# A change to a kernel

A Trainium2 kernel in raw Bass. Each change is traced through the code before it is run; then its result is given, and at the end why.

## The inputs

From the reference program:

~~~python
kernel_name = 'mk_adaln_d1_jaxref_r8_ff96c9'
~~~

The reference program's inputs, by name, type and shape:

~~~text
L0_attn_x: float32 [16, 256, 128]
L0_attn_w_q: float32 [128, 128]
L0_attn_w_k: float32 [128, 128]
L0_attn_w_v: float32 [128, 128]
L0_attn_w_o: float32 [128, 128]
L0_ffn_k0: bool [256, 512]
L0_ffn_k1: bool [512, 512]
L0_ffn_k2: bool [512, 128]
L0_ffn_s0: float32 []
L0_ffn_s1: float32 []
L0_ffn_s2: float32 []
L0_c: float32 [16, 128]
L0_wmod: float32 [128, 768]
~~~

## The kernel

This version passes the check below. Parts that the changes do not touch are left out, as marked.

~~~python
import concourse.bass as bass
from concourse import mybir
from contextlib import ExitStack
import numpy as np
BATCHES, SEQ, EMB, HEADS = 16, 256, 128, 16
HEAD_DIM = EMB // HEADS
HIDDEN = 512
LANES = 128
TILES = SEQ // LANES
PARTS = 3
PRODUCTS = [(0, 0), (0, 1), (0, 2), (1, 0), (1, 1), (2, 0)]
STACK = len(PRODUCTS) * HEAD_DIM
SCORE_ROWS = STACK + PARTS
MCOLS = PARTS * HEADS
RING = 4
QUAD = 4
EPS = 1e-5
TWO_BF16_ONES = float(np.array([0x3F803F80], np.uint32).view(np.float32)[0])
GROUP = 4
# ... lines 20 to 27 stand in the diff
    def __init__(self, turn, k):
        self.turn, self.k = turn, k
        self.slot, self.pair = k % RING, k % 2
        self.known = k if isinstance(turn, int) else None
    def plus(self, d):
        return Batch(self.turn, self.k + d)
    def exists(self):
        return self.known is None or 0 <= self.known < BATCHES
    def number(self):
        return self.turn * RING + self.k
    def count(self, each, extra):
        return self.turn * (RING * each) + (self.k * each + extra)
    def in_slot(self, each):
        return self.turn * each + (self.k // RING + 1) * each
    def capped(self, ahead):
        n = self.count(1, ahead)
        return min(n, BATCHES) if isinstance(n, int) else n
def wait(engine, sem, value):
    if not isinstance(value, int) or value > 0:
        engine.wait_ge(sem, value)
def adaln_block(nc: bass.Bass, x, wq, wk, wv, wo, rope, eye, c_t, wmod, k0, k1, k2, scales, out):
    f32, f32r, bf16, u8 = mybir.dt.float32, mybir.dt.float32r, mybir.dt.bfloat16, mybir.dt.uint8
    ALU, ACT, AX = mybir.AluOpType, mybir.ActivationFunctionType, mybir.AxisListType
    x_v = x.rearrange("b (p t) e -> p b t e", t=TILES)
    out_v = out.rearrange("b (p t) e -> p b t e", t=TILES)
    ctx = ExitStack()
    with ctx:
        def sb(name, shape, dt=f32):
            return ctx.enter_context(nc.sbuf_tensor(name, shape, dt))
        def ps(name, shape):
            return ctx.enter_context(nc.psum_tensor(name, shape, f32))
        def sem(name):
            return ctx.enter_context(nc.semaphore(name))
        X = sb("X", [LANES, BATCHES, TILES, EMB])
        WQ = sb("WQ", [EMB, 2, EMB])
        WK = sb("WK", [EMB, 2, EMB])
        WV = sb("WV", [EMB, EMB])
        WO = sb("WO", [EMB, EMB])
        ROPE = sb("ROPE", [LANES, 2, 2 * SEQ])
        EYE = sb("EYE", [LANES, LANES])
        EYEB = sb("EYEB", [LANES, LANES], bf16)
        CT = sb("CT", [EMB, BATCHES])
        SILU = sb("SILU", [EMB, 3, BATCHES])
        WMOD = sb("WMOD", [EMB, 6 * EMB])
        MOD = sb("MOD", [EMB, 6, BATCHES])
        GATE = sb("GATE", [EMB, 4, 2, BATCHES])
# ... lines 74 to 77 left out
        BN = sb("BN", [LANES, TILES, 6])
        MEANVAR = sb("MEANVAR", [LANES, 2, TILES, 2])
        CONST = sb("CONST", [LANES, 3, GROUP])
        LN = sb("LN", [LANES, 4, TILES])
        XH = sb("XH", [LANES, TILES, EMB])
        HT = sb("HT", [EMB, SEQ])
# ... lines 84 to 86 left out
        QKP = [sb(f"QKP{n}", [LANES, 2, PARTS, SEQ], bf16) for n in range(2)]
        ST = [sb(f"ST{r}", [LANES, HEADS // 2, 2, SEQ], bf16) for r in range(RING)]
        VS = [sb(f"VS{r}", [LANES, TILES, HEADS, 32]) for r in range(RING)]
        NMAX = sb("NMAX", [LANES, 2, TILES, 2, HEADS // 2])
        NREST = sb("NREST", [LANES, TILES, 2, HEADS // 2])
        NPART = sb("NPART", [LANES, TILES, LANES], bf16)
        MROW = sb("MROW", [MCOLS, SEQ], bf16)
        PT = sb("PT", [LANES, 2 * QUAD, TILES, SEQ])
        OTS = sb("OTS", [LANES, HEADS // QUAD, SEQ])
# ... lines 96 to 102 stand in the diff
        W0 = sb("W0", [EMB, HIDDEN], f32r)
        W1 = sb("W1", [LANES, BLOCKS, HIDDEN], f32r)
        W2 = sb("W2", [LANES, BLOCKS, EMB], f32r)
        FBN = sb("FBN", [LANES, GROUP, 6])
        FMV = sb("FMV", [LANES, GROUP, 2])
        FLN = sb("FLN", [LANES, 4, GROUP])
        FXH = sb("FXH", [LANES, GROUP, EMB])
        FH = sb("FH", [EMB, 2, SEQ])
        WDIFF = sb("WDIFF", [EMB, HIDDEN])
        FHHI = sb("FHHI", [EMB, 2 * SEQ], f32r)
        FHLO = sb("FHLO", [EMB, 2 * SEQ], f32r)
        HI = [sb(f"HI{n}", [LANES, BLOCKS, GROUP * LANES], f32r) for n in range(2)]
        LO = [sb(f"LO{n}", [LANES, BLOCKS, GROUP * LANES], f32r) for n in range(2)]
        FY = sb("FY", [EMB, 2, SEQ])
        OUT = sb("OUT", [LANES, GROUP, EMB])
        S1 = [ps(f"S1{n}", [LANES, TILES, SEQ]) for n in range(3)]
        S2 = [ps(f"S2{n}", [LANES, TILES, SEQ]) for n in range(2)]
# ... lines 120 to 125 stand in the diff
        x_loaded = [sem(f"x_loaded{n}") for n in range(5)]
        eye_loaded, wqk_loaded, wv_loaded, wo_loaded = sem("eye_loaded"), sem("wqk_loaded"), sem("wv_loaded"), sem("wo_loaded")
        gates_loaded, rope_loaded = sem("gates_loaded"), sem("rope_loaded")
        mod_loaded = sem("mod_loaded")
        ffn_loaded = sem("ffn_loaded")
        npart_set = sem("npart_set")
        ones_set, row_ones_set, eyeb_set = sem("ones_set"), sem("row_ones_set"), sem("eyeb_set")
        c_exp, silu_step, mod_ready, mod_step = sem("c_exp"), sem("silu_step"), sem("mod_ready"), sem("mod_step")
        bn_ready, stats_ready, ln_step, ln_ready = sem("bn_ready"), sem("stats_ready"), sem("ln_step"), sem("ln_ready")
        xhat_ready, xT_ready, hT_ready = sem("xhat_ready"), sem("xT_ready"), sem("hT_ready")
        q_ready, k_ready, v_ready, v_copied = sem("q_ready"), sem("k_ready"), sem("v_ready"), sem("v_copied")
        turned_q, turned_k, sum_ready = sem("turned_q"), sem("turned_k"), sem("sum_ready")
        part1, rest_ready, part2, part3 = sem("part1"), sem("rest_ready"), sem("part2"), sem("part3")
        stack_ready = [sem(f"stack_ready{n}") for n in range(RING)]
        mrows_ready = [sem(f"mrows_ready{n}") for n in range(RING)]
        s1_ready, max_ready, mpart_step, mparts_ready = sem("s1_ready"), sem("max_ready"), sem("mpart_step"), sem("mparts_ready")
# ... lines 142 to 149 stand in the diff
        sign_step, wdiff_ready = sem("sign_step"), sem("wdiff_ready")
        block_ready, hi_ready, lo_ready = sem("block_ready"), sem("hi_ready"), sem("lo_ready")
        y_ready, y_gated, y_back, out_ready, out_stored = (sem("y_ready"), sem("y_gated"), sem("y_back"),
                                                           sem("out_ready"), sem("out_stored"))
        STACK_DMAS = 2 * len(PRODUCTS)
        X_CHUNKS = [0, 1, 2, 4, 8, 16]
        def s1_bank(h):
            return 1 if h == HEADS - 1 else h % 3
# ... lines 158 to 163 stand in the diff
            return PA
        def x_chunk(b):
            return max(n for n in range(5) if X_CHUNKS[n] <= b)
        def layer_bank(g, layer, f):
            if layer == 0:
                f = (1, 2, 0, 1)[f] if isinstance(g, int) and g == 0 else (4, 0, 1, 2)[f]
            return FBANKS[f][:, :, :].rearrange("p a t -> p (a t)")
        block = ctx.enter_context(nc.Block())
        @block.sync
        def _(sp):
# ... lines 174 to 177 left out
            sp.dma_start(WMOD[:, 0:2 * EMB], wmod[:, 0:2 * EMB]).then_inc(mod_loaded, 16)
            sp.dma_start(EYE[:, :], eye).then_inc(eye_loaded, 16)
# ... lines 180 to 184 left out
            sp.dma_start(WMOD[:, 2 * EMB:6 * EMB], wmod[:, 2 * EMB:6 * EMB]).then_inc(gates_loaded, 16)
            sp.dma_start(SCALE[:, :], scales.to_broadcast([LANES, 3])).then_inc(gates_loaded, 16)
            load_x(2)
            sp.dma_start(WO[:, :], wo).then_inc(wo_loaded, 16)
# ... lines 189 to 193 left out
            def stack(b, parts, last):
                wait(sp, parts, b.count(1, 1))
                if b.known is not None and b.known < RING and last == 0:
                    sp.wait_ge(row_ones_set, b.known + 1)
                for j, (qp, kp) in enumerate(PRODUCTS):
                    for half in range(2 if max(qp, kp) == last else 0):
# ... lines 200 to 202 left out
            def max_rows(b):
                wait(sp, mT_copied, b.count(1, 1))
# ... lines 205 to 208 left out
            def whole_stack(b):
                for last, parts in enumerate((part1, part2, part3)):
                    stack(b, parts, last)
            def iteration(b):
                if b.plus(1).exists():
                    max_rows(b.plus(1))
                if b.plus(3).exists():
                    whole_stack(b.plus(3))
# ... lines 217 to 222 left out
            iteration(Batch(0, 0))
            with sp.Fori(0, 3) as turn:
                for j in range(RING):
                    iteration(Batch(turn, 1 + j))
            for b in range(13, BATCHES):
                iteration(Batch(0, b))
            for g in range(GROUPS):
                sp.wait_ge(out_ready, g + 1)
                sp.dma_start(out_v[:, 2 * g:2 * g + 2, :, :], OUT[:, :, :]).then_inc(out_stored, 16)
# ... lines 232 to 237 stand in the diff
                pool.memset(VS[r][:, :, :, HEAD_DIM + 1:32], 0.0)
                pool.memset(VS[r][:, :, :, HEAD_DIM:HEAD_DIM + 1], 1.0).then_inc(ones_set, 1)
            def layer_norm(b):
                wait(pool, stats_ready, b.count(1, 1))
                wait(pool, xhat_ready, b.count(1, 0))
                mv = MEANVAR[:, b.pair]
                pool.tensor_tensor(LN[:, 0, :], mv[:, :, 1], CONST[:, 1, 0:TILES], ALU.add).then_inc(ln_step, 1)
                pool.tensor_tensor(LN[:, 2, :], mv[:, :, 0], CONST[:, 2, 0:TILES], ALU.mult).then_inc(ln_step, 1)
                wait(pool, ln_step, b.count(3, 1))
                pool.tensor_tensor(LN[:, 1, :], LN[:, 0, :], CONST[:, 0, 0:TILES], ALU.pow).then_inc(ln_step, 1)
                wait(pool, ln_step, b.count(3, 3))
                pool.tensor_tensor(LN[:, 3, :], LN[:, 2, :], LN[:, 1, :], ALU.mult).then_inc(ln_ready, 1)
# ... lines 250 to 262 left out
                                   ALU.subtract).then_inc(part3, 1)
            def first_part(b):
                if b.k > 1 or b.known is None:
                    before = b.plus(-2)
                    wait(pool, stack_ready[before.slot], before.in_slot(16 * STACK_DMAS))
                wait(pool, s2_ready, b.count(HEADS, -(RING - 1) * HEADS))
                pool.tensor_tensor(QKP[b.pair][:, :, 0, :], TURNED[:, :, 0:SEQ], TURNED[:, :, SEQ:2 * SEQ],
                                   ALU.add).then_inc(part1, 1)
# ... lines 271 to 279 stand in the diff
            row_ones(0)
            pool.wait_ge(row_ones_set, 1)
            layer_norm(Batch(0, 0))
            row_ones(1)
            layer_norm(Batch(0, 1))
            constants(0)
            pool.memset(NPART[:, :, :], 0.0).then_inc(npart_set, 1)
            constants(1)
            for n in range(2):
                pool.wait_ge(turned_k, n + 1)
                first_part(Batch(0, n))
                pool.wait_ge(sum_ready, n + 1)
                pool.wait_ge(part1, n + 1)
                second_part(Batch(0, n))
                if n == 0:
                    layer_norm(Batch(0, 2))
# ... lines 296 to 301 stand in the diff
            with pool.Fori(0, 3) as turn:
                for j in range(RING):
                    iteration(Batch(turn, 1 + j))
            pool.wait_ge(ffn_loaded, 48)
            pool.wait_ge(sign_step, 5)
            pool.tensor_scalar(W1[:, :, :], U1[:, :, :], SIGN2[:, 0, 1:2], SIGN2[:, 1, 1:2],
                               ALU.mult, ALU.add).then_inc(fw_ready, 1)
            pool.tensor_scalar(W2[:, :, :], U2[:, :, :], 2.0, -1.0, ALU.mult, ALU.add).then_inc(fw_ready, 1)
            def f_norm(g):
                pool.wait_ge(f_stats, g + 1)
                if not isinstance(g, int) or g > 0:
                    pool.wait_ge(f_xhat, g)
                pool.tensor_tensor(FLN[:, 0, :], FMV[:, :, 1], CONST[:, 1, :], ALU.add).then_inc(f_ln_step, 1)
                pool.wait_ge(f_ln_step, g * 3 + 1)
                pool.tensor_tensor(FLN[:, 1, :], FLN[:, 0, :], CONST[:, 0, :], ALU.pow).then_inc(f_ln_step, 1)
                pool.wait_ge(f_ln_step, g * 3 + 2)
                pool.tensor_tensor(FLN[:, 2, :], FMV[:, :, 0], FLN[:, 1, :], ALU.mult).then_inc(f_ln_step, 1)
                pool.wait_ge(f_ln_step, g * 3 + 3)
                pool.tensor_tensor(FLN[:, 3, :], FLN[:, 2, :], CONST[:, 2, :], ALU.mult).then_inc(f_ln, 1)
            def h_low(g):
# ... lines 322 to 330 stand in the diff
        @block.scalar
        def _(act):
            act.wait_ge(mod_loaded, 32)
            act.activation(SILU[:, 0, :], CT[:, :], ACT.Exp, scale=-1.0).then_inc(c_exp, 1)
            def normalise(b):
                wait(act, ln_ready, b.count(1, 1))
                wait(act, xT_ready, b.count(1, 0))
                for t in range(TILES):
                    ins = act.activation(XH[:, t, :], X[:, at(b), t, :], ACT.Identity,
                                         bias=LN[:, 3, t:t + 1], scale=LN[:, 1, t:t + 1])
                ins.then_inc(xhat_ready, 1)
            def at(b):
                return b.known if b.known is not None else bass.ds(b.number(), 1)
            def col(tile, j, b):
                n = b.number() if b.known is None else b.known
                return tile[:, j, bass.ds(n, 1)] if b.known is None else tile[:, j, n:n + 1]
            def modulate(b):
                wait(act, xT_ready, b.count(1, 1))
                if b.known == 0:
                    act.wait_ge(mod_step, 2)
                act.activation(HT[:, :], PA[:, 0:SEQ], ACT.Identity, bias=col(MOD, 0, b),
                               scale=col(MOD, 1, b)).then_inc(hT_ready, 1)
            def copy_v(b):
                wait(act, v_ready, b.count(1, 1))
                wait(act, pv_ready, b.count(4, -4 * (RING - 1)))
                if b.known is not None and b.known < RING:
                    act.wait_ge(ones_set, b.known + 1)
                act.activation(VS[b.slot][:, :, :, 0:HEAD_DIM],
                               projection_bank(b, "v")[:, 0:SEQ].rearrange("p (t h d) -> p t h d", t=TILES, h=HEADS),
                               ACT.Copy).then_inc(v_copied, 1)
            def exps(b, h):
                wait(act, s2_ready, b.count(HEADS, h + 1))
                if h % QUAD == 0:
                    wait(act, pv_ready, b.count(4, h // QUAD - 1))
                act.activation(PT[:, h % (2 * QUAD), :, :], S2[h % 2][:, :, :], ACT.Exp).then_inc(exp_ready, 1)
            def copy_ot(b, half):
                wait(act, pv_ready, b.count(4, 2 * half + 2))
                wait(act, y_turned, b.count(2, 0))
                act.activation(OTS[:, 2 * half:2 * half + 2, :], OT[:, :, :],
                               ACT.Copy).then_inc(ot_copied, 1)
            def copy_yt(b):
                wait(act, yT_ready, b.count(1, 1))
                wait(act, o_ready, b.count(1, 0))
                act.activation(YT[:, :], PB[:, 0:SEQ], ACT.Copy).then_inc(yT_copied, 1)
            def copy_mt(b):
                wait(act, mT_ready, b.count(1, 1))
                if b.k > 0 or b.known is None:
# ... lines 378 to 389 stand in the diff
                    if b.exists():
                        exps(b, h)
                    if tail.exists():
                        if h == ACT_AT["copy_ot1"]:
# ... lines 394 to 401 stand in the diff
                        if h == ACT_AT["modulate"]:
                            modulate(prep)
                        if h == ACT_AT["copy_v"]:
                            copy_v(prep)
                    if b.exists() and h == ACT_AT["copy_ot0"]:
                        copy_ot(b, 0)
                    if b.known == BATCHES - 1 and h == FIRST_AT["turn"]:
                        f_mod(0)
                    if b.plus(1).exists() and h == ACT_AT["copy_mt"]:
                        copy_mt(b.plus(1))
            normalise(Batch(0, 0))
            for n in range(3):
                modulate(Batch(0, n))
                if n < 2:
# ... lines 416 to 421 stand in the diff
                    iteration(Batch(turn, 1 + j))
            for b in range(13, BATCHES - 1):
                iteration(Batch(0, b))
            def f_mod(g):
                act.wait_ge(f_xT, g + 1)
                if not isinstance(g, int) or g > 0:
                    act.wait_ge(f_hlo, g)
                for u in range(2):
                    n = g * 2 + u
                    c = slice(n, n + 1) if isinstance(g, int) else bass.ds(n, 1)
                    ins = act.activation(FH[:, u, :], PA[:, u * SEQ:(u + 1) * SEQ], ACT.Identity,
                                         bias=MOD[:, 3, c], scale=MOD[:, 4, c])
# ... lines 434 to 437 left out
            def f_gate(g):
# ... lines 439 to 441 left out
                for u in range(2):
                    n = g * 2 + u
                    c = slice(n, n + 1) if isinstance(g, int) else bass.ds(n, 1)
                    ins = act.activation(FY[:, u, :], PB[:, u * SEQ:(u + 1) * SEQ], ACT.Identity,
                                         scale=MOD[:, 5, c])
# ... lines 447 to 455 left out
                    for kb in range(BLOCKS):
                        f_relu(g + 1, 0, kb)
                f_gate(g)
            last = Batch(0, BATCHES - 1)
            iteration(last)
            copy_ot(last, 1)
            f_mod(1)
            f_relu(0, 1, 0)
# ... lines 464 to 470 stand in the diff
            f_gate(0)
            with act.Fori(1, GROUPS - 1) as g:
                f_group(g, True)
            f_group(GROUPS - 1, False)
        @block.vector
        def _(dve):
            def at(b):
                return b.known if b.known is not None else bass.ds(b.number(), 1)
            def statistics(b):
                if b.known is not None and b.known < 4:
                    dve.wait_ge(x_loaded[x_chunk(b.known)], 16)
                wait(dve, stats_ready, b.count(1, 0))
                wait(dve, ln_ready, b.count(1, -1))
                for t in range(TILES):
                    dve.bn_stats(BN[:, t, :], X[:, at(b), t, :]).then_inc(bn_ready, 1)
            def aggregate(b):
                for t in range(TILES):
                    ins = dve.bn_aggr(MEANVAR[:, b.pair, t, :], BN[:, t, :])
                ins.then_inc(stats_ready, 1)
            def modulation_first():
                dve.wait_ge(mod_ready, 1)
                dve.tensor_copy(MOD[:, 0, :], PB[:, 0:BATCHES]).then_inc(mod_step, 1)
                dve.tensor_scalar(MOD[:, 1, :], PB[:, BATCHES:2 * BATCHES], 1.0, None, ALU.add).then_inc(mod_step, 1)
            def modulation():
                dve.wait_ge(mod_ready, 2)
                dve.tensor_copy(MOD[:, 2:6, :], PB[:, 2 * BATCHES:6 * BATCHES].rearrange("p (j b) -> p j b", j=4)).then_inc(mod_step, 1)
                dve.wait_ge(mod_step, 3)
                dve.tensor_scalar(MOD[:, 4, :], MOD[:, 4, :], 1.0, None, ALU.add)
                dve.tensor_scalar(GATE[:, 0], MOD[:, 2:6:3, :], -1.0, None, ALU.mult)
                dve.tensor_scalar(GATE[:, 1], MOD[:, 2:6:3, :], 0.0, 2.0, ALU.is_ge, ALU.mult).then_inc(mod_step, 1)
                dve.wait_ge(mod_step, 4)
                dve.tensor_tensor(GATE[:, 2], MOD[:, 2:6:3, :], GATE[:, 0], ALU.max).then_inc(mod_step, 1)
                dve.wait_ge(mod_step, 5)
                dve.tensor_scalar(GATE[:, 3], GATE[:, 2], 0.25, None, ALU.max)
                dve.tensor_scalar(GATE[:, 0], GATE[:, 1], -1.0, None, ALU.add).then_inc(mod_step, 1)
                dve.wait_ge(mod_step, 6)
                dve.tensor_tensor(MOD[:, 2:6:3, :], GATE[:, 0], GATE[:, 3], ALU.mult).then_inc(mod_step, 1)
                dve.wait_ge(mod_step, 7)
                dve.tensor_scalar(SIGN[:, :], SCALE[:, 0:2], 0.0, 2.0, ALU.is_ge, ALU.mult).then_inc(sign_step, 1)
# ... lines 510 to 512 left out
                dve.tensor_tensor(SIZE[:, 0:2], SCALE[:, 0:2], SIGN[:, :], ALU.mult)
                dve.tensor_scalar(SIGN2[:, 0, :], SIGN[:, :], 2.0, None, ALU.mult)
                dve.tensor_scalar(SIGN2[:, 1, :], SIGN[:, :], -1.0, None, ALU.mult).then_inc(sign_step, 1)
                dve.wait_ge(sign_step, 3)
                dve.tensor_scalar(SIZE[:, 2:3], SIZE[:, 0:1], SIZE[:, 1:2], 8.0, ALU.mult, ALU.mult).then_inc(sign_step, 1)
                dve.wait_ge(sign_step, 4)
                dve.tensor_tensor(SIZE[:, 3:4], SIZE[:, 2:3], SCALE[:, 2:3], ALU.mult).then_inc(sign_step, 1)
                dve.wait_ge(sign_step, 5)
                dve.tensor_scalar(MOD[:, 5, :], MOD[:, 5, :], SIZE[:, 3:4], None, ALU.mult).then_inc(mod_step, 1)
            def turn_q(b):
                wait(dve, q_ready, b.count(1, 1))
                wait(dve, part1, b.count(1, 0))
                if b.known in (1, 2):
                    dve.wait_ge(sum_ready, b.known)
                dve.tensor_tensor(TURNED[:, 0, :], projection_bank(b, "q")[:, :], ROPE[:, 0, :], ALU.mult).then_inc(turned_q, 1)
            def turn_k(b):
                wait(dve, k_ready, b.count(1, 1))
                dve.tensor_tensor(TURNED[:, 1, :], projection_bank(b, "k")[:, :], ROPE[:, 1, :], ALU.mult).then_inc(turned_k, 1)
# ... lines 531 to 536 left out
            def split_max(b):
                wait(dve, max_ready, b.count(HEADS, HEADS))
                wait(dve, mT_ready, b.count(1, 0))
                if b.known == 0:
# ... lines 541 to 550 left out
                                  ALU.subtract).then_inc(mparts_ready, 1)
            def normalise_y(b, t):
                wait(dve, y_turned, b.count(2, t + 1))
                if t == 0:
                    wait(dve, yT_ready, b.count(1, 0))
                y = PB[:, :].rearrange("p (h c) -> p h c", c=32)
                dve.reciprocal(RDEN[:, t, :], y[:, :, HEAD_DIM]).then_inc(rden_ready, 1)
                wait(dve, rden_ready, b.count(2, t + 1))
                dve.tensor_tensor(YN[:, t, :].rearrange("p (h d) -> p h d", d=HEAD_DIM), y[:, :, 0:HEAD_DIM],
# ... lines 560 to 568 stand in the diff
                if prep.exists():
                    statistics(prep)
                for h in range(HEADS):
                    m = b.plus(1 + (h + LEAD) // HEADS)
                    if prep.exists() and h == 0:
                        wait(dve, bn_ready, prep.count(TILES, TILES))
                    if m.exists():
                        maximum(m, (h + LEAD) % HEADS)
                    if prep.exists() and h == 0:
                        aggregate(prep)
                    if tail.exists():
                        if h == DVE_AT["y0"]:
                            normalise_y(tail, 0)
                        if h == DVE_AT["y1"]:
                            normalise_y(tail, 1)
                        if h == DVE_AT["add"]:
                            add_attention(tail)
                    if prep.exists():
# ... lines 587 to 590 left out
                    if b.plus(1).exists() and h == DVE_AT["split"]:
                        split_max(b.plus(1))
                    if b.known == BATCHES - 3 and h == 6:
                        weights()
                    if b.known == BATCHES - 2:
                        if h == 2:
                            dve.wait_ge(x1_ready, 4)
# ... lines 598 to 608 left out
                    if b.known == BATCHES - 1 and h == FIRST_AT["turn"]:
                        h_high(0)
                    if b.known == BATCHES - 1 and h in FIRST_AT["blocks"]:
                        high(0, 0, FIRST_AT["blocks"].index(h))
                        low(0, 0, FIRST_AT["blocks"].index(h))
            def tile_at(g, t, n=1):
                return slice(g * GROUP + t, g * GROUP + t + n) if isinstance(g, int) else bass.ds(g * GROUP + t, n)
# ... lines 616 to 626 left out
            def f_normalise(g):
# ... lines 628 to 630 left out
                for t in range(GROUP):
                    ins = dve.tensor_scalar(FXH[:, t:t + 1, :], XF[:, tile_at(g, t), :], FLN[:, 1, t:t + 1],
                                            FLN[:, 3, t:t + 1], ALU.mult, ALU.add)
# ... lines 634 to 637 left out
            def weights():
# ... lines 639 to 642 left out
                dve.tensor_scalar(W0[:, :], WDIFF[:, :], SIGN[:, 0:1], None, ALU.mult).then_inc(fw_ready, 1)
# ... lines 644 to 650 left out
            def f_output(g):
# ... lines 652 to 654 left out
                dve.tensor_tensor(OUT[:, :, :], OT[:, :, :].rearrange("p a (t e) -> p (a t) e", e=EMB),
# ... lines 656 to 689 left out
            def measure(b):
                statistics(b)
                dve.wait_ge(bn_ready, TILES * (b.known + 1))
# ... lines 693 to 700 left out
            dve.tensor_tensor(SILU[:, 0, :], SILU[:, 2, :], CT[:, :], ALU.mult).then_inc(silu_step, 1)
# ... lines 702 to 719 left out
            dve.tensor_copy(EYEB[:, :], EYE[:, :]).then_inc(eyeb_set, 1)
# ... lines 721 to 731 left out
            for b in range(13, BATCHES - 1):
                iteration(Batch(0, b))
            last = Batch(0, BATCHES - 1)
            iteration(last)
            f_normalise(1)
            normalise_y(last, 0)
            low(0, 1, 0)
            normalise_y(last, 1)
            h_high(1)
            dve.wait_ge(x1_ready, BATCHES - 1)
# ... lines 742 to 747 left out
            add_attention(last)
            for kb in range(BLOCKS):
                low(1, 0, kb)
            dve.wait_ge(x1_ready, BATCHES)
# ... lines 752 to 757 left out
        def _(pe):
            def modulation(js):
                for j in js:
                    ins = pe.matmul(PB[:, j * BATCHES:(j + 1) * BATCHES], WMOD[:, j * EMB:(j + 1) * EMB],
                                    SILU[:, 0, :], start=True, stop=True)
                ins.then_inc(mod_ready, 1)
            pe.wait_ge(mod_loaded, 32)
            pe.wait_ge(silu_step, 3)
            modulation((0, 1))
            pe.wait_ge(eye_loaded, 16)
            def turn_x(b):
                wait(pe, xhat_ready, b.count(1, 1))
# ... lines 770 to 776 stand in the diff
            def project(b, which, w, ready, free, free_at):
                wait(pe, free, free_at)
                bank = projection_bank(b, which)
                for s in range(2):
                    ins = pe.matmul(bank[:, s * SEQ:(s + 1) * SEQ], w[:, s, :], HT[:, :], start=True, stop=True)
                ins.then_inc(ready, 1)
            def project_v(b):
                if b.known in (0, 1, 2):
                    wait(pe, v_copied, b.known)
# ... lines 786 to 788 left out
                for t in range(TILES):
# ... lines 790 to 792 left out
            def scores_for_max(b, h):
# ... lines 794 to 798 left out
                for t in range(TILES):
# ... lines 800 to 802 left out
            def turn_max(b):
                wait(pe, mparts_ready, b.count(1, 1))
                wait(pe, yT_copied, b.count(1, -1))
                if b.known == 0:
                    pe.wait_ge(mod_step, 3)
                    pe.wait_ge(eyeb_set, 1)
                for t in range(TILES):
# ... lines 810 to 812 left out
            def shifted_scores(b, h):
                base, n = 64 * (h % 2), h // 2
                if h == 0:
                    wait(pe, mrows_ready[b.slot], b.in_slot(32))
                wait(pe, exp_ready, b.count(HEADS, h - 1))
                rows = ST[b.slot][base:base + SCORE_ROWS, n, :, :]
                for t in range(TILES):
                    ins = pe.matmul(S2[h % 2][:, t, :], rows[:, 1, t * LANES:(t + 1) * LANES], rows[:, 0, :],
                                    start=True, stop=True)
# ... lines 822 to 827 stand in the diff
                for c in range(QUAD):
                    h = QUAD * quad + c
                    ins = pe.matmul(OT[32 * c:32 * c + 32, quad % 2, :], VS[b.slot][:, t, h, :],
                                    PT[:, h % (2 * QUAD), t, :], start=(t == 0), stop=(t == TILES - 1))
                if t == TILES - 1:
                    ins.then_inc(pv_ready, 1)
# ... lines 834 to 840 stand in the diff
                    ins = pe.transpose(PB[:, q * LANES:(q + 1) * LANES], OTS[:, q, t * LANES:(t + 1) * LANES], EYE[:, :])
                ins.then_inc(y_turned, 1)
            def turn_y_back(b):
                wait(pe, y_normed, b.count(2, 2))
                for t in range(TILES):
                    ins = pe.transpose(PB[:, t * LANES:(t + 1) * LANES], YN[:, t, :], EYE[:, :])
# ... lines 847 to 862 stand in the diff
                    if b.exists():
                        shifted_scores(b, h)
                    m = b.plus(1 + (h + LEAD) // HEADS)
                    if m.exists():
                        scores_for_max(m, (h + LEAD) % HEADS)
                    if tail.exists():
                        if h in (0, 1):
                            weigh_values(tail, 3, h)
                        if h == PE_AT["turn_y0"]:
                            turn_y(tail, 0)
                        if h == PE_AT["turn_y1"]:
                            turn_y(tail, 1)
                        if h == PE_AT["turn_y_back"]:
# ... lines 876 to 883 stand in the diff
                    if prep.exists():
                        if h == PE_AT["turn_x"]:
                            turn_x(prep)
                        if h == PE_AT["q"]:
                            project(prep, "q", WQ, q_ready, hT_ready, prep.count(1, 1))
                        if h == PE_AT["k"]:
                            project(prep, "k", WK, k_ready, turned_q, prep.count(1, 1))
                        if h == PE_AT["v"]:
                            project_v(prep)
                    if b.plus(1).exists() and h == PE_AT["turn_max"]:
                        turn_max(b.plus(1))
# ... lines 895 to 901 stand in the diff
                            pe.wait_ge(fw_ready, 3)
                            pe.wait_ge(f_hT, 1)
                        if h in FIRST_AT["blocks"]:
                            f_layer0(0, (FIRST_AT["blocks"].index(h),))
            def f_turn(g):
                pe.wait_ge(f_xhat, g + 1)
                if not isinstance(g, int) or g > 0:
                    pe.wait_ge(f_hT, g)
                for t in range(GROUP):
                    ins = pe.transpose(PA[:, t * LANES:(t + 1) * LANES], FXH[:, t, :], EYE[:, :])
# ... lines 912 to 935 left out
            def f_layer2(g):
                if not isinstance(g, int) or g > 0:
                    pe.wait_ge(y_gated, g)
                for kb in range(BLOCKS):
                    pe.wait_ge(lo_ready, g * 8 + (kb + 5))
                    pe.matmul(PB[:, :], W2[:, kb, :], HI[1][:, kb, :], start=(kb == 0), stop=False)
                    ins = pe.matmul(PB[:, :], W2[:, kb, :], LO[1][:, kb, :], start=False, stop=(kb == BLOCKS - 1))
                ins.then_inc(y_ready, 1)
            def f_turn_back(g):
# ... lines 945 to 947 left out
                for t in range(GROUP):
                    ins = pe.transpose(OT[:, t // 2, (t % 2) * LANES:(t % 2 + 1) * LANES],
                                       FY[:, t // 2, (t % 2) * LANES:(t % 2 + 1) * LANES], EYE[:, :])
                ins.then_inc(y_back, 1)
            def f_group(g, more):
# ... lines 953 to 961 left out
                f_layer2(g)
            for b in (Batch(0, n) for n in range(3)):
                turn_x(b)
                if b.known == 0:
                    pe.wait_ge(wqk_loaded, 32)
                if b.known == 1:
                    pe.wait_ge(gates_loaded, 32)
                    modulation((2, 3, 4, 5))
                wait(pe, turned_q, b.known)
                project(b, "q", WQ, q_ready, hT_ready, b.count(1, 1))
                project(b, "k", WK, k_ready, turned_k, b.known)
                if b.known == 0:
                    pe.wait_ge(wv_loaded, 16)
                project_v(b)
            for h in range(HEADS):
                scores_for_max(Batch(0, 0), h)
# ... lines 978 to 983 stand in the diff
                    iteration(Batch(turn, 1 + j))
            for b in range(13, BATCHES - 1):
                iteration(Batch(0, b))
            last = Batch(0, BATCHES - 1)
            iteration(last)
# ... lines 989 to 995 stand in the diff
            turn_y(last, 1)
            f_layer1(0, 1)
            turn_y_back(last)
            f_layer1(0, 2)
# ... lines 1000 to 1010 stand in the diff
            f_turn_back(GROUPS - 1)
def rope_table():
    i = np.arange(HEAD_DIM // 2, dtype=np.float32)
    rate = np.power(np.float32(10000.0), np.float32(2.0) * i / np.float32(HEAD_DIM))
    theta = np.arange(SEQ, dtype=np.float32)[:, None] * rate[None, :]
    theta = theta.astype(np.float64)
    cos, sin = np.cos(theta), np.sin(theta)
    position = np.arange(SEQ).reshape(LANES, TILES).T.reshape(-1)
    table = np.zeros((LANES, 2, 2, SEQ), np.float64)
    for p in range(LANES):
        d = p % 64 // (HEADS // 2)
        for s, scale in enumerate((1.0 / np.sqrt(HEAD_DIM), 1.0)):
            table[p, s, 0] = cos[position, d // 2] * scale
            table[p, s, 1] = sin[position, d // 2] * scale * (1 if d % 2 else -1)
    return table.reshape(LANES, 2, 2 * SEQ).astype(np.float32)
def kernel(**inputs):
# ... lines 1027 to 1029 left out
    def plain_and_swapped(w):
        w = w.reshape(HEADS // 2, 2, HEAD_DIM // 2, 2, EMB)
        both = np.stack([w, w[:, :, :, ::-1]], 0).reshape(2, HEADS // 2, 2, HEAD_DIM, EMB)
        return both.transpose(4, 0, 2, 3, 1).reshape(EMB, 2, EMB)
# ... lines 1034 to 1052 left out
    out = nc.dram_tensor("out", (BATCHES, SEQ, EMB), mybir.dt.float32, kind="ExternalOutput").ap()
# ... lines 1054 to 1056 left out
~~~

## The check

Each version is built for the chip and then run in the instruction-level simulator with its race detector on. The run must end, and the outputs must be finite and agree with the reference within bounds. A version can fail by a data race, a semaphore race, a deadlock, NaN or inf, wrong values, a read of memory that it has not written, or a refusal by the build. The simulator fills memory that was never written with NaN and refuses most reads of bytes that still belong to an earlier tile.

## Change 1, to the kernel above

~~~diff
--- before.py
+++ after.py
@@ -20,8 +20,8 @@
 GROUPS = BATCHES * TILES // GROUP
 BLOCKS = HIDDEN // LANES
 LEAD = 6
-PE_AT = dict(values=(4, 5, 8, 9, 12, 14), turn_x=4, q=6, k=8, v=10, turn_max=11, turn_y0=3, turn_y1=5, turn_y_back=8, out=13, turn_out=15)
-ACT_AT = dict(normalise=3, modulate=4, copy_v=10, copy_ot0=9, copy_ot1=1, copy_mt=11, copy_yt=8, gate=13)
+PE_AT = dict(values=(4, 5, 8, 9, 12, 14), turn_x=4, q=6, k=8, v=10, turn_max=11, turn_y0=3, turn_y1=5, turn_y_back=8, out=13)
+ACT_AT = dict(normalise=3, modulate=4, copy_v=10, copy_ot0=9, copy_ot1=1, copy_mt=11, copy_yt=8)
 FIRST_AT = dict(turn=2, blocks=(6, 7, 10, 11))
 DVE_AT = dict(y0=3, y1=5, q=6, k=8, split=9, add=15)
 class Batch:
@@ -96,7 +96,9 @@
         RDEN = sb("RDEN", [LANES, TILES, HEADS])
         YN = sb("YN", [LANES, TILES, EMB])
         YT = sb("YT", [EMB, SEQ])
-        OE = sb("OE", [EMB, SEQ])
+        ONES = sb("ONES", [LANES, LANES])
+        GA = sb("GA", [LANES, BATCHES, EMB])
+        WOG = sb("WOG", [EMB, EMB])
         U0 = sb("U0", [EMB, 2, HIDDEN], u8)
         U1 = sb("U1", [LANES, BLOCKS, HIDDEN], u8)
         U2 = sb("U2", [LANES, BLOCKS, EMB], u8)
@@ -120,6 +122,7 @@
         OT = ps("OT", [LANES, 2, SEQ])
         PA = ps("PA", [LANES, 2 * SEQ])
         PB = ps("PB", [LANES, 2 * SEQ])
+        DIAG = PT[:, 0:QUAD, :, :].rearrange("p h t s -> p (h t s)").rearrange("p (b e) -> p b e", e=EMB)
         MT_PSUM = PB[:, 0:SEQ // 2].bitcast(bf16)
         START = {"q": S2[0], "k": S2[1], "v": OT}
         FBANKS = S1 + S2
@@ -142,8 +145,8 @@
         mT_ready, mT_copied = sem("mT_ready"), sem("mT_copied")
         s2_ready, exp_ready, pv_ready, ot_copied = sem("s2_ready"), sem("exp_ready"), sem("pv_ready"), sem("ot_copied")
         y_turned, rden_ready, y_normed = sem("y_turned"), sem("rden_ready"), sem("y_normed")
-        yT_ready, yT_copied, o_ready, o_gated = sem("yT_ready"), sem("yT_copied"), sem("o_ready"), sem("o_gated")
-        o_turned, x1_ready = sem("o_turned"), sem("x1_ready")
+        yT_ready, yT_copied, o_ready, x1_ready = sem("yT_ready"), sem("yT_copied"), sem("o_ready"), sem("x1_ready")
+        diag_ready, gates_spread, ga_ready, wog_ready = sem("diag_ready"), sem("gates_spread"), sem("ga_ready"), sem("wog_ready")
         fw_ready = sem("fw_ready")
         f_bn, f_stats, f_ln_step, f_ln = sem("f_bn"), sem("f_stats"), sem("f_ln_step"), sem("f_ln")
         f_xhat, f_xT, f_hT, f_hhi, f_hlo = sem("f_xhat"), sem("f_xT"), sem("f_hT"), sem("f_hhi"), sem("f_hlo")
@@ -158,6 +161,8 @@
         def s1_bank_read(h):
             before = [g for g in range(h - HEADS, h) if s1_bank(g % HEADS) == s1_bank(h)]
             return before[-1] + 1
+        def spread_bank(n):
+            return OT[:, :, :].rearrange("p a t -> p (a t)") if n % 2 else PA[:, :]
         def projection_bank(b, which):
             if b.known in (0, 1, 2):
                 return START[which][:, :, :].rearrange("p a t -> p (a t)")
@@ -232,6 +237,7 @@
             sp.wait_ge(out_stored, 16 * GROUPS)
         @block.gpsimd
         def _(pool):
+            pool.memset(ONES[:, :], 1.0)
             for n, value in enumerate((-0.5, EPS, -1.0)):
                 pool.memset(CONST[:, n, :], value)
             def constants(r):
@@ -271,9 +277,19 @@
             def second_part(b):
                 pool.tensor_tensor(QKP[b.pair][:, :, 1, :], QK[:, :, :], QKP[b.pair][:, :, 0, :],
                                    ALU.subtract).then_inc(part2, 1)
+            def gate_weights(b):
+                if b.known == 0:
+                    pool.wait_ge(wo_loaded, 16)
+                    pool.wait_ge(ga_ready, 4)
+                wait(pool, o_ready, b.count(1, 0))
+                ga = GA[:, b.known, :] if b.known is not None else GA[:, bass.ds(b.number(), 1), :].rearrange("p o e -> p (o e)")
+                pool.tensor_tensor(WOG[:, :], WO[:, :], ga, ALU.mult).then_inc(wog_ready, 1)
             def iteration(b):
                 if b.plus(3).exists():
                     layer_norm(b.plus(3))
+                if b.plus(-1).exists():
+                    gate_weights(b.plus(-1))
+                if b.plus(3).exists():
                     rotate_and_split(b.plus(3))
             def row_ones(r):
                 pool.memset(ST[r][:, :, 1, :].bitcast(f32), TWO_BF16_ONES).then_inc(row_ones_set, 1)
@@ -296,6 +312,9 @@
                     row_ones(2)
                     constants(2)
             rotate_and_split(Batch(0, 2))
+            pool.wait_ge(mod_step, 8)
+            pool.tensor_tensor(DIAG, EYE[:, :].unsqueeze(1).to_broadcast([EMB, BATCHES, EMB]),
+                               MOD[:, 2, :].unsqueeze(2).to_broadcast([EMB, BATCHES, EMB]), ALU.mult).then_inc(diag_ready, 1)
             row_ones(3)
             constants(3)
             iteration(Batch(0, 0))
@@ -322,9 +341,14 @@
                 pool.wait_ge(f_hhi, g + 1)
                 pool.tensor_tensor(FHLO[:, :], FH[:, :, :].rearrange("p a t -> p (a t)"),
                                    FHHI[:, :].bitcast(f32), ALU.subtract).then_inc(f_hlo, 1)
-            for g in range(2):
-                f_norm(g)
-                h_low(g)
+            gate_weights(Batch(0, 12))
+            gate_weights(Batch(0, 13))
+            f_norm(0)
+            gate_weights(Batch(0, 14))
+            h_low(0)
+            f_norm(1)
+            gate_weights(Batch(0, 15))
+            h_low(1)
             with pool.Fori(2, GROUPS) as g:
                 f_norm(g)
                 h_low(g)
@@ -378,12 +402,6 @@
                     before = b.plus(-1)
                     wait(act, mrows_ready[before.slot], before.in_slot(32))
                 act.activation(MROW[:, :], MT_PSUM[0:MCOLS, :], ACT.Copy).then_inc(mT_copied, 1)
-            def gate(b):
-                wait(act, o_ready, b.count(1, 1))
-                wait(act, o_turned, b.count(1, 0))
-                if b.known == 0:
-                    act.wait_ge(mod_step, 8)
-                act.activation(OE[:, :], PA[:, 0:SEQ], ACT.Identity, scale=col(MOD, 2, b)).then_inc(o_gated, 1)
             def iteration(b):
                 tail, prep = b.plus(-1), b.plus(3)
                 for h in range(HEADS):
@@ -394,8 +412,6 @@
                             copy_ot(tail, 1)
                         if h == ACT_AT["copy_yt"]:
                             copy_yt(tail)
-                        if h == ACT_AT["gate"]:
-                            gate(tail)
                     if prep.exists():
                         if h == ACT_AT["normalise"]:
                             normalise(prep)
@@ -416,6 +432,9 @@
                     normalise(Batch(0, n + 1))
                 copy_v(Batch(0, n))
             copy_mt(Batch(0, 0))
+            for n in range(4):
+                act.wait_ge(gates_spread, n + 1)
+                act.activation(GA[:, 4 * n:4 * n + 4, :].rearrange("p b e -> p (b e)"), spread_bank(n), ACT.Copy).then_inc(ga_ready, 1)
             iteration(Batch(0, 0))
             with act.Fori(0, 3) as turn:
                 for j in range(RING):
@@ -464,7 +483,6 @@
             f_relu(0, 1, 1)
             copy_yt(last)
             f_relu(0, 1, 2)
-            gate(last)
             f_relu(0, 1, 3)
             for kb in range(BLOCKS):
                 f_relu(1, 0, kb)
@@ -560,9 +578,9 @@
                                   RDEN[:, t, :].unsqueeze(2).to_broadcast([LANES, HEADS, HEAD_DIM]),
                                   ALU.mult).then_inc(y_normed, 1)
             def add_attention(b):
-                wait(dve, o_turned, b.count(1, 1))
+                wait(dve, o_ready, b.count(1, 1))
                 xs = X[:, at(b), :, :] if b.known is not None else X[:, at(b), :, :].rearrange("p o t e -> p (o t) e")
-                dve.tensor_tensor(xs, PB[:, 0:SEQ].rearrange("p (t e) -> p t e", t=TILES), xs,
+                dve.tensor_tensor(xs, PA[:, 0:SEQ].rearrange("p (t e) -> p t e", t=TILES), xs,
                                   ALU.add).then_inc(x1_ready, 1)
             def iteration(b):
                 tail, prep = b.plus(-1), b.plus(3)
@@ -770,7 +788,9 @@
                 if b.known in (0, 1, 2):
                     wait(pe, hT_ready, b.known)
                 else:
-                    wait(pe, o_gated, b.count(1, -4))
+                    wait(pe, x1_ready, b.count(1, -4))
+                    if b.known == 3:
+                        pe.wait_ge(ga_ready, 4)
                 for t in range(TILES):
                     ins = pe.transpose(PA[:, t * LANES:(t + 1) * LANES], XH[:, t, :], EYE[:, :])
                 ins.then_inc(xT_ready, 1)
@@ -822,6 +842,8 @@
                 ins.then_inc(s2_ready, 1)
             def weigh_values(b, quad, t):
                 if t == 0:
+                    if b.known == 0 and quad == 0:
+                        pe.wait_ge(ga_ready, 4)
                     wait(pe, exp_ready, b.count(HEADS, QUAD * quad + QUAD))
                     wait(pe, v_copied, 3 if b.known == 0 else b.count(1, 1))
                     wait(pe, ot_copied, b.count(2, quad // 2))
@@ -834,7 +856,7 @@
             def turn_y(b, t):
                 if t == 0:
                     wait(pe, ot_copied, b.count(2, 2))
-                    wait(pe, x1_ready, b.count(1, 0))
+                    wait(pe, mT_copied, b.capped(2))
                 else:
                     wait(pe, y_normed, b.count(2, 1))
                 for q in range(HEADS // QUAD):
@@ -847,16 +869,12 @@
                 ins.then_inc(yT_ready, 1)
             def project_out(b):
                 wait(pe, yT_copied, b.count(1, 1))
+                wait(pe, wog_ready, b.count(1, 1))
                 wait(pe, v_copied, b.capped(5))
-                if b.known == 0:
-                    pe.wait_ge(wo_loaded, 16)
-                pe.matmul(PA[:, 0:SEQ], WO[:, :], YT[:, :], start=True, stop=True).then_inc(o_ready, 1)
-            def turn_out(b):
-                wait(pe, o_gated, b.count(1, 1))
-                wait(pe, mT_copied, b.capped(3))
                 for t in range(TILES):
-                    ins = pe.transpose(PB[:, t * LANES:(t + 1) * LANES], OE[:, t * LANES:(t + 1) * LANES], EYE[:, :])
-                ins.then_inc(o_turned, 1)
+                    ins = pe.matmul(PA[:, t * LANES:(t + 1) * LANES], YT[:, t * LANES:(t + 1) * LANES], WOG[:, :],
+                                    start=True, stop=True)
+                ins.then_inc(o_ready, 1)
             def iteration(b):
                 tail, prep = b.plus(-1), b.plus(3)
                 for h in range(HEADS):
@@ -876,8 +894,6 @@
                             turn_y_back(tail)
                         if h == PE_AT["out"]:
                             project_out(tail)
-                        if h == PE_AT["turn_out"]:
-                            turn_out(tail)
                     if b.exists() and h in PE_AT["values"]:
                         step = PE_AT["values"].index(h)
                         weigh_values(b, step // TILES, step % TILES)
@@ -895,7 +911,7 @@
                     if b.known == BATCHES - 1:
                         if h == FIRST_AT["turn"]:
                             pe.wait_ge(v_copied, BATCHES)
-                            pe.wait_ge(o_gated, BATCHES - 2)
+                            pe.wait_ge(x1_ready, BATCHES - 2)
                             f_turn(0)
                         if h == FIRST_AT["blocks"][0]:
                             pe.wait_ge(max_ready, HEADS * BATCHES)
@@ -978,6 +994,14 @@
             turn_max(Batch(0, 0))
             for h in range(LEAD):
                 scores_for_max(Batch(0, 1), h)
+            pe.wait_ge(diag_ready, 1)
+            for n in range(4):
+                if n == 1:
+                    pe.wait_ge(v_copied, 3)
+                if n > 1:
+                    pe.wait_ge(ga_ready, n - 1)
+                pe.matmul(spread_bank(n), ONES[:, :], DIAG[:, 4 * n:4 * n + 4, :].rearrange("p b e -> p (b e)"),
+                          start=True, stop=True).then_inc(gates_spread, 1)
             iteration(Batch(0, 0))
             with pe.Fori(0, 3) as turn:
                 for j in range(RING):
@@ -989,7 +1013,7 @@
             weigh_values(last, 3, 0)
             weigh_values(last, 3, 1)
             pe.wait_ge(exp_ready, HEADS * BATCHES)
-            pe.wait_ge(o_gated, BATCHES - 1)
+            pe.wait_ge(x1_ready, BATCHES - 1)
             f_turn(1)
             turn_y(last, 0)
             f_layer1(0, 0)
@@ -1000,11 +1024,9 @@
             pe.wait_ge(f_hT, 2)
             project_out(last)
             f_layer1(0, 3)
-            turn_out(last)
             f_layer0(1)
+            f_layer2(0)
             pe.wait_ge(x1_ready, BATCHES)
-            f_layer2(0)
-            pe.wait_ge(o_gated, BATCHES)
             with pe.Fori(1, GROUPS - 1) as g:
                 f_group(g, True)
             f_group(GROUPS - 1, False)
~~~

### Trace

1. The hunks, in order.
- `PE_AT` loses `turn_out`; `ACT_AT` loses `gate`.
- SBUF: `OE` goes; `ONES`, `GA` and `WOG` come.
- `DIAG` is a view of `PT[:, 0:4]`.
- Semaphores: `o_gated` and `o_turned` go; `diag_ready`, `gates_spread`, `ga_ready` and `wog_ready` come.
- `spread_bank` gives PA for even n, OT for odd n.
- Pool: `ONES` memset, `gate_weights`, the `DIAG` product, and a new order at the tail.
- ACT: `gate` goes; four copies into `GA` come.
- DVE: `add_attention` reads PA after `o_ready`.
- PE: `turn_x`, `weigh_values`, `turn_y`, `project_out` and the final waits change; `turn_out` goes; four spread matmuls come.

2. Arithmetic. `DIAG[k,b,e]` = EYE[k,e]·MOD[k,2,b]. The ONES matmul sums over k, so every output row holds MOD[e,2,b], and `GA[p,b,e]` is gate e of batch b on all partitions. `WOG[k,e]` = WO[k,e]·GA. The new product takes `YT[:, t*LANES...]` as stationary and gives PA[s, t·128+e], which is the old projection, gated and already turned. `add_attention` views PA as `p (t e)`, which matches.

3. Shapes. `PT[:, 0:QUAD]` has 4·2·256 = 2048 floats = 16·128. Each spread output is 512 fp32, one bank. The two matmuls of `project_out` both start in the same bank, but on disjoint columns and with no accumulation, so clearing bits loses no data. Pool touches only SBUF operands: ONES, EYE, MOD, WO, GA, WOG, DIAG.

4. Space. Added: 512 + 8192 + 512, less 1024, so 8192 bytes. The printed tensors come to about 181,000 bytes before the change, so about 189,000 after, against about 208 KiB. There is room.

5. ONES has no increment. PE reads it after `diag_ready`, from a later pool instruction over all partitions. Each Q7 core handles its share of instructions in order, so completion of the later one on all cores covers the memset.

6. Does `DIAG` read written bytes? MOD row 2 is final at `mod_step` 7, and the wait is for 8, the last increment of `modulation()`. That function had to wait for `mod_ready` 2, which PE raised after `pe.wait_ge(eye_loaded, 16)`, so EYE is covered. Can 8 arrive? PE's `turn_max(Batch(0, 0))` needs `mod_step` 3 before PE's first iteration, so DVE runs `modulation()` in its prologue. What pool now delays, `row_ones(3)` and `constants(3)`, is first needed for batch 3.

7. Spread, n = 0..3. n=0 writes PA: its last reader, `modulate` of batch 2, was waited for through `hT_ready` 3 in `project`. n=1 writes OT: `v_copied` 3 covers the starting v banks. n=2 waits `ga_ready` 1, n=3 waits `ga_ready` 2, so each bank's previous copy has finished. ACT copy n waits `gates_spread` n+1. ACT reaches these after `copy_mt(0)`, whose producer is earlier on PE. No cycle is visible.

8. After the spread. PA is next written by `turn_x(3)`, where `b.known == 3` holds and `ga_ready` 4 is waited. OT is next written by `weigh_values(Batch(0,0),0,0)`, also waiting 4. PT slots 0..3 are overwritten by `exps(0, ...)` on ACT, which already waited `gates_spread` 4, so all DIAG reads are over.

9. `gate_weights` has `if b.known == 0`. The first call is from `iteration(Batch(turn, 1))`, so b is `Batch(turn, 0)` with known None: neither `wo_loaded` nor `ga_ready` is waited there. Does GA remain ordered? `layer_norm(b.plus(3))` comes first, with batch 4 waiting `xhat_ready` 4. That comes from `normalise(3)` in ACT's first iteration, after the four GA copies on a strict FIFO. GA is ordered.

10. WO under the same dead branch. The old PE wait had the same `known == 0` and its batch 0 was also in the loop, so it too never ran. What else orders the load? Pool waits `stack_ready` for DMAs that SP issued after WO. The Trainium skill's DMA page states that an increment lands after every earlier write of its SDMA engine, though a later DMA on fewer engines proves less. The later loads of X, probably waited by DVE before `stats_ready` 5, are in left-out lines. This remains the one loose place; pool arrives no less informed than PE was, though slightly earlier.

11. WOG and YT in the steady state. Pool rewrites WOG for b after `o_ready` b, so `project_out(b-1)` has read it; PE waits `wog_ready` b+1. `copy_yt` waits `o_ready` b. In loop iteration 5: layer_norm(8), gate_weights(4) needing `o_ready` 4 from PE iteration 4, then rotate(8). PE iteration 5 needs `wog_ready` 5 at h=13, and pool gives it before rotate, so no cycle.

12. PA after `project_out`. With prep b, `turn_x` waits `x1_ready` b−4. In iteration 5, b=8 needs 4: adds 0..3 done, the last PA readers. In iterations 13 and 14 no `turn_x` runs. Is `project_out(13)` then ordered after add(12)? Add(12) precedes `normalise_y(13, ...)` on DVE's FIFO; `turn_y_back(13)` waits `y_normed` 28, so it is. `f_turn(0)` waits `x1_ready` 14, `f_turn(1)` 15, and `f_hT` 1 and 2 precede the projections of 14 and 15.

13. PB after `turn_out` is gone. `turn_y(b,0)` waits `mT_copied` b+2: in iteration b+1 the last `turn_max` was for batch b+1, which makes b+2 copies. The earlier reader `copy_yt(b-1)` was waited in `project_out(b-1)`. `turn_max(i+1)` waits `yT_copied` i, the tail of that iteration. For b=15 the cap gives 16.

14. Tail of pool. gate 12 and 13 need `o_ready` 12 and 13, from PE iterations 12 and 13. `f_norm(0)` needs group 0 statistics in DVE iteration 14. gate 14 needs `o_ready` 14, and `project_out(14)` is at iteration 15, h=13. `h_low(0)` needs `f_hhi` 1 from DVE iteration 15, h=2. `f_norm(1)` then gate 15 needs `o_ready` 15; PE's `project_out(15)` comes after `f_turn(1)`, which needs `f_ln` 2 already given. `h_low(1)` follows. The order of statistics inside left-out DVE lines is not shown, but nothing printed makes them wait for gate 15.

15. `f_layer2(0)` now stands before `x1_ready` 16. It writes PB, whose last reader `copy_yt(last)` was waited in `project_out(last)`; add(15) reads PA now. Its `lo_ready` 5..8 comes from `f_layer1(0, 0..3)`, earlier on PE. The f_group loop's PA write comes after `x1_ready` 16.

16. Weighing. The riskiest new access is DIAG inside PT, closed by `act.wait_ge(gates_spread, n + 1)`; the next is `turn_y` on PB, closed by `mT_copied`. The doubt is WO in step 10, where a fault would be a data race. The forecast is a pass.

Verdict before the run: it passes the check (chance of passing: 83 in 100).

### Result

The version passed the check.

## Why change 1 passed

A near version deadlocked:

~~~text
DeadlockException: Deadlock detected!
simulate(): machine quiescent with 10 timeline(s) still parked — deadlock:
  Core 0: DVE waits for ACT, ACT waits for PE, PE waits for DVE.
  The program has branches, so an instruction said to be still to come may never run.
  Core 0: DVE is stuck at I-2341 (TensorCopy, kernel.py:655): f_hT (Sem175) is 0 and must be >= 1. ACT I-1297 (Activation, kernel.py:451) would add 1, but comes 1 instruction after I-1296, where ACT is stuck; 2 more instructions would add to it.
[cut]
~~~

From that version to this one:

~~~diff
--- before.py
+++ after.py
@@ -912,5 +912,5 @@
                         if h == FIRST_AT["turn"]:
                             pe.wait_ge(v_copied, BATCHES)
-                            pe.wait_ge(x1_ready, BATCHES - 1)
+                            pe.wait_ge(x1_ready, BATCHES - 2)
                             f_turn(0)
                         if h == FIRST_AT["blocks"][0]:
~~~

The tightest place is the wait before `f_turn(0)`, on PE in `iteration(last)` at h = 2: `pe.wait_ge(x1_ready, BATCHES - 2)`, that is 14. `f_turn(0)` overwrites PA. The last earlier data there is `project_out(13)`, read by `add_attention(13)`, which raises `x1_ready` to 14 in DVE's iteration 14 at h = 15. DVE reaches that before it blocks in `h_high(0)` at h = 2 of iteration 15, so 14 is both sufficient and reachable.

The near version asks for 15. That increment is `add_attention(14)`, DVE iteration 15, h = 15, and needs `project_out(14)`, PE iteration 15, h = 13, itself behind the wait. The message shows DVE stuck with `f_hT` at 0 and ACT stuck one instruction before the increment, likely in `f_mod(0)` waiting for `f_xT`. It says PE waits for DVE but cuts PE's line; the single differing line makes it likely this wait.

The rule comes from the code, and the message confirms the cycle: a wait must not ask for an increment that its own engine's later instructions enable. A count below 14 would leave the read by `add_attention(13)` unprotected by this wait (not run).

The trace in hindsight. The decisive step is 12, which names `x1_ready` 14 for `f_turn(0)` and shows it protects PA. It does not test whether 14 can arrive; step 14 passes near this, placing `f_hhi` 1 at DVE iteration 15, h = 2. Step 16 ranks DIAG as riskiest and omits the wait that the near version breaks.

Step 4 is false: "The printed tensors come to about 181,000 bytes"; they sum to 174,304 before the change, 182,496 after. The growth of 8192 is right, and the result settles the space.

Steps 6, 10 and 14 lean on left-out lines. Step 10's "probably" about the X loads is a guess: the detector reported no race on WO in this run, which settles nothing about the chip.

To carry over. When a wait is moved to a semaphore raised later in the pipeline, check both that its count covers the last reader of the buffer and that the increment for that count does not depend on later instructions of the waiting engine.
